# A change to a kernel

A Trainium2 kernel in raw Bass. Each change is traced through the code before it is run; then its result is given, and at the end why.

## The inputs

From the reference program:

~~~python
kernel_name = 'mk_adj_resnorm_d4_adj_r2_d854c2'
~~~

The reference program's inputs, by name, type and shape:

~~~text
x: float32 [64, 128, 256]
adj: int32 [128, 128]
L0_gnn_W: float32 [256, 256]
L0_gnn_a_src: float32 [256]
L0_gnn_a_dst: float32 [256]
L1_gnn_Wq: float32 [256, 256]
L1_gnn_bq: float32 [256]
L1_gnn_Wk: float32 [256, 256]
L1_gnn_bk: float32 [256]
L1_gnn_Wv: float32 [256, 256]
L1_gnn_bv: float32 [256]
L1_gnn_Wo: float32 [256, 256]
L1_gnn_bo: float32 [256]
L2_gnn_W_heads: float32 [4, 256, 256]
L2_gnn_a_heads: float32 [4, 512]
L2_gnn_W_out: float32 [1024, 256]
L2_gnn_a_out: float32 [512]
L2_gnn_w1: float32 [256, 256]
L2_gnn_b1: float32 [256]
L2_gnn_w2: float32 [256, 256]
L2_gnn_b2: float32 [256]
L2_gnn_ln_gamma: float32 [256]
L2_gnn_ln_beta: float32 [256]
L3_gnn_W: float32 [256, 512]
L3_gnn_b: float32 [256]
~~~

## The kernel

This version passes the check below. Parts that the changes do not touch are left out, as marked.

~~~python
from contextlib import ExitStack
import numpy as np
import concourse.bass as bass
from concourse import mybir
F32 = mybir.dt.float32
F32R = mybir.dt.float32r
I32 = mybir.dt.int32
ALU = mybir.AluOpType
ACT = mybir.ActivationFunctionType
AX = mybir.AxisListType.X
P = 128
D = 256
C = D // P
G = 2
H1 = 8
DH = D // H1
R = P // DH
H2 = 4
MASK = -1.0e9
EPS = 1e-5
SLOPE0, SLOPE2 = 0.2, 0.01
SCALE = 1.0 / float(np.sqrt(DH))
_COLS = [("W0", C * (D + 2)), ("Wq", C * D), ("Wk", C * D), ("Wv", C * D), ("Wo", C * D),
         ("Wh", H2 * C * D), ("Wout", H2 * C * (D + 2)), ("w1", C * D), ("w2", C * D),
         ("W3", C * 2 * D), ("Wa", C * P), ("adjT", P)]
OFF = {}
WTOT = 0
for _n, _w in _COLS:
    OFF[_n] = (WTOT, WTOT + _w)
    WTOT += _w
_ROWS = ["bo", "b2", "gamma", "beta", "b3"]
def build(nc, x_n, x_t, weights, adj, adj_t, att_rows, rows, cols, out):
    B = x_n.shape[0]
    NG = B // G
    xn_v = x_n.rearrange("(g b) n d -> g n b d", b=G)
    out_v = out.rearrange("(g b) n d -> g n b d", b=G)
    with ExitStack() as ctx:
        def sb(name, shape, dt=F32):
            return ctx.enter_context(nc.sbuf_tensor(name, shape, dt))
        def sem(name):
            return ctx.enter_context(nc.semaphore(name))
        ps = ctx.enter_context(nc.psum_tensor("ps", [P, 8, 512], F32))
        w_hi = sb("w_hi", [P, WTOT], F32R)
        w_lo = sb("w_lo", [P, WTOT], F32R)
        rowsb = sb("rowsb", [P, len(_ROWS), D])
        colsb = sb("colsb", [P, 4, C])
# ... lines 47 to 64 left out
        def both(name, *dims):
            return view(w_hi, name, *dims), view(w_lo, name, *dims)
        W0, Wq, Wk, Wv, Wo = both("W0", C, D + 2), both("Wq", C, D), both("Wk", C, D), both("Wv", C, D), both("Wo", C, D)
        WH, WOUT = both("Wh", H2, C, D), both("Wout", H2 * C, D + 2)
        W1, W2, W3, WA = both("w1", C, D), both("w2", C, D), both("W3", C, 2 * D), both("Wa", C, P)
        ADJT = view(w_hi, "adjT")
        row = {n: rowsb[:, k, :].unsqueeze(1).to_broadcast([P, G, D]) for k, n in enumerate(_ROWS)}
        BQ, BK, BV, B1 = range(4)
        xn = sb("xn", [P, G, D])
        xt = sb("xt", [P, C, G * P])
# ... lines 75 to 77 left out
        with nc.sbuf_tensor("w_raw", [P, WTOT], F32) as w_raw:
# ... lines 79 to 81 left out
        wh = sb("wh_hi", [P, G, D], F32R), sb("wh_lo", [P, G, D], F32R)
# ... lines 83 to 87 left out
        oT = sb("oT_hi", [P, C, G * P], F32R), sb("oT_lo", [P, C, G * P], F32R)
# ... lines 89 to 96 left out
        xb = sb("xb", [P, G, D])
        x2 = sb("x2_hi", [P, G, D], F32R), sb("x2_lo", [P, G, D], F32R)
# ... lines 99 to 103 left out
        wh3 = x2
# ... lines 105 to 107 left out
        ob = sb("ob", [P, G, D])
# ... lines 109 to 121 left out
            p2_ps p2_hi p2_lo g_ps g_hi g_lo h_ps h_e h_e1 h_f h_hi h_lo wh3_ps wh3_hi wh3_lo ec3
            z3_ps g3_m g3_d g3_t g3_w g3_p g3_r p3_ps p3_hi p3_lo av3_ps o3_e o3_e1 o3_z o3
            oT_ps oT_hi oT_lo ob f1_ps hid_hi hid_f hid_lo f2_ps y2 n2_st n2_mv n2_ve n2_rs n2 n2g y3
            n3_st n3_mv n3_ve n3_rs x3 x3T_ps x3T_hi x3T_lo x3d mm_ps x3m mj_hi mj_lo am_ps
            y4 n4_st n4_mv n4_ve n4_rs x4 out""".split()
        S = {n: sem("s_" + n) for n in names}
        def three(pe, dst, a, b, start, stop):
            nc.tensor.matmul(dst, a[0], b[1], start=start, stop=False)
            nc.tensor.matmul(dst, a[1], b[0], start=False, stop=False)
            return nc.tensor.matmul(dst, a[0], b[0], start=False, stop=stop)
        def part(pair, *idx):
            return pair[0][idx], pair[1][idx]
        def f(ap):
            return ap.bitcast(F32)
        ALL = slice(None)
        def node(b):
            return slice(b * P, (b + 1) * P)
        def steps(front, back):
            f_names = ["x0", "wh", "g0a", "g0b", "g0c", "pt0", "av0", "n0", "x1T", "qk", "v",
                       "sA", "sB", "pA", "pB", "oA", "sC", "sD", "pC", "pD", "oB", "wo", "n1"]
            b_names = ["x2T", "er", "g2a", "g2b", "g2c", "g2d", "gx", "hT0", "hT1", "hT2", "hT3", "wh3",
                       "g3a", "g3b", "g3c", "pt3", "av3", "oT", "f1", "f2", "n2", "n3", "x3T", "mm", "am", "n4"]
            return ([("f", n) for n in f_names] if front else []) + ([("b", n) for n in b_names] if back else [])
        def run(table, i_front, i_back):
            for side, n in steps(i_front is not None, i_back is not None):
                if n in table:
                    table[n](i_front if side == "f" else i_back)
        block = ctx.enter_context(nc.Block())
        @block.sync
        def _(sp):
            for src, dst in ((weights, w_raw), (rows, rowsb), (cols, colsb), (adj, adj_i), (adj_t, adjt_i)):
                sp.dma_start(dst[:], src).then_inc(S["prep_dma"], 16)
            sp.dma_start(m2[:].rearrange("p g h n -> p (g h n)"), att_rows[:, 0:G * H2 * P]).then_inc(S["prep_dma"], 16)
            sp.dma_start(t2[:].rearrange("p g h n -> p (g h n)"), att_rows[:, G * H2 * P:2 * G * H2 * P]).then_inc(S["prep_dma"], 16)
            sp.dma_start(he[:].rearrange("p g n -> p (g n)"), att_rows[:, 2 * G * H2 * P:]).then_inc(S["prep_dma"], 16)
            def x0(i):
                sp.dma_start(xt[:].rearrange("p c n -> p (c n)"), x_t[i]).then_inc(S["xt_in"], 16)
                sp.dma_start(xn[:], xn_v[i]).then_inc(S["x_in"], 16)
            def x0_next(i):
                sp.wait_ge(S["xt_hi"], i + 1)
                sp.wait_ge(S["xt_lo"], i + 1)
                sp.dma_start(xt[:].rearrange("p c n -> p (c n)"), x_t[i + 1]).then_inc(S["xt_in"], 16)
                sp.wait_ge(S["x2T_ps"], i + 1)
                sp.wait_ge(S["x2_hi"], i + 1)
                sp.wait_ge(S["x2_lo"], i + 1)
                sp.wait_ge(S["xb"], i + 1)
                sp.dma_start(xn[:], xn_v[i + 1]).then_inc(S["x_in"], 16)
            def stack(i):
                for name, pair, dst, order in (("q", qq, qs, (0, 0, 1)), ("k", kk, ks, (0, 1, 0))):
                    sp.wait_ge(S[name + "_hi"], C * (i + 1))
                    sp.wait_ge(S[name + "_lo"], C * (i + 1))
                    for j, which in enumerate(order):
                        for r in range(R):
                            sp.dma_start(f(dst[DH * j:DH * (j + 1), r]), f(pair[which][DH * r:DH * (r + 1)])) \
                              .then_inc(S[name + "_stack"], 16)
            def store(i):
                sp.wait_ge(S["x4"], G * (i + 1))
                sp.dma_start(out_v[i], ob[:]).then_inc(S["out"], 16)
            x0(0)
            with_loop(nc, sp, NG, {"qk": stack, "n4": store}, run, after_load=x0_next)
            sp.wait_ge(S["out"], 16 * NG)
        @block.gpsimd
        def _(pool):
            nc.gpsimd.memset(ident[:], 0.0).then_inc(S["prep_id"], 1)
            nc.gpsimd.memset(eps_t[:], EPS).then_inc(S["prep_id"], 1)
            nc.gpsimd.memset(pow_t[:], -0.5).then_inc(S["prep_id"], 1)
            pool.wait_ge(S["prep_id"], 3)
            nc.gpsimd.affine_select(out=ident[:], in_=ident[:], compare_op=ALU.not_equal, fill=1.0, base=0,
                                    pattern=[[-1, P]], channel_multiplier=1).then_inc(S["prep_id"], 1)
            pool.wait_ge(S["prep"], 1)
            def rsqrt(i, n, mv, ve, rs):
                pool.wait_ge(S[n + "_mv"], G * (i + 1))
                nc.gpsimd.tensor_tensor(ve, mv[:, :, 1], eps_t[:], ALU.add).then_inc(S[n + "_ve"], 1)
                pool.wait_ge(S[n + "_ve"], i + 1)
                nc.gpsimd.tensor_tensor(rs, ve, pow_t[:], ALU.pow).then_inc(S[n + "_rs"], 1)
            def x0(i):
                pool.wait_ge(S["xt_hi"], i + 1)
                nc.gpsimd.tensor_tensor(xT[1][:], xt[:], f(xT[0][:]), ALU.subtract).then_inc(S["xt_lo"], 1)
            def n0(i):
                rsqrt(i, "n0", f_mv[:, 0], f_ve[:, 0], f_rs[:, 0])
            def x1T(i):
                pool.wait_ge(S["x1"], G * (i + 1))
                nc.gpsimd.tensor_tensor(xr[:], xn[:], row["bo"], ALU.add).then_inc(S["xr"], 1)
            def norm_probs(u):
                def fn(i):
                    pool.wait_ge(S["s_p"], R * (4 * i + u + 1))
                    pool.wait_ge(S["s_rec"], 4 * i + u + 1)
                    nc.gpsimd.tensor_tensor(sm[:, u % 2], sm[:, u % 2], s1rec[:, u % 2].unsqueeze(2).to_broadcast([P, R, P]),
                                            ALU.mult).then_inc(S["s_pn"], 1)
                return fn
            def n1(i):
                rsqrt(i, "n1", f_mv[:, 1], f_ve[:, 1], f_rs[:, 1])
            def x2T(i):
                pool.wait_ge(S["x2"], G * (i + 1))
                nc.gpsimd.tensor_tensor(xb[:], xn[:], row["beta"], ALU.add).then_inc(S["xb"], 1)
                pool.wait_ge(S["x2_hi"], i + 1)
                nc.gpsimd.tensor_tensor(x2[1][:], xn[:], f(x2[0][:]), ALU.subtract).then_inc(S["x2_lo"], 1)
            def g2c(i):
                for b in range(G):
                    pool.wait_ge(S["g2_p"], H2 * (G * i + b + 1))
                    pool.wait_ge(S["g2_r"], G * i + b + 1)
                    nc.gpsimd.tensor_tensor(t2[:, b], t2[:, b], b_small[:, 7, b].unsqueeze(2).to_broadcast([P, H2, P]),
                                            ALU.mult).then_inc(S["g2_pn"], 1)
            def h_low(h):
                def fn(i):
                    pool.wait_ge(S["h_hi"], H2 * i + h + 1)
                    nc.gpsimd.tensor_tensor(hT[1][:, h], hf[:, h % 2].rearrange("p (c n) -> p c n", c=C), f(hT[0][:, h]),
                                            ALU.subtract).then_inc(S["h_lo"], 1)
                return fn
            def oT_(i):
                pool.wait_ge(S["oT_ps"], i + 1)
                nc.gpsimd.tensor_tensor(ob[:], ob[:], row["b2"], ALU.add).then_inc(S["ob"], 1)
            def n2(i):
                rsqrt(i, "n2", b_mv[:, 0], b_ve[:, 0], b_rs[:, 0])
                pool.wait_ge(S["n2"], G * (i + 1))
                nc.gpsimd.tensor_tensor(ob[:], ob[:], row["gamma"], ALU.mult).then_inc(S["n2g"], 1)
                pool.wait_ge(S["n2g"], i + 1)
                nc.gpsimd.tensor_tensor(ob[:], ob[:], xb[:], ALU.add).then_inc(S["y3"], 1)
            def n3(i):
                rsqrt(i, "n3", b_mv[:, 1], b_ve[:, 1], b_rs[:, 1])
            def x3T(i):
                pool.wait_ge(S["x3"], G * (i + 1))
                nc.gpsimd.tensor_tensor(x3d[:], ob[:], row["b3"], ALU.add).then_inc(S["x3d"], 1)
            def n4(i):
                rsqrt(i, "n4", b_mv[:, 2], b_ve[:, 2], b_rs[:, 2])
            with_loop(nc, pool, NG, {
                "x0": x0, "n0": n0, "x1T": x1T, "pA": norm_probs(0), "pB": norm_probs(1), "pC": norm_probs(2),
                "pD": norm_probs(3), "n1": n1, "x2T": x2T, "g2c": g2c, "hT0": h_low(0), "hT1": h_low(1),
                "hT2": h_low(2), "hT3": h_low(3), "oT": oT_, "n2": n2, "n3": n3, "x3T": x3T, "n4": n4}, run)
        @block.scalar
        def _(act):
            act.wait_ge(S["prep"], 1)
            def high(name, count, dst, src, ready, func=ACT.Identity, **kw):
                act.wait_ge(S[ready], count)
                nc.scalar.activation(dst, src, func, **kw).then_inc(S[name], 1)
            def whh(i, n, pair, bank0):
                for b in range(G):
                    high(n + "_hi", G * i + b + 1, pair[0][:, b], ps[:, bank0 + b, 0:D], n + "_ps")
            def scaled(i, n, small, m, t, slope, T, b=0, G_=1):
                act.wait_ge(S[n + "_d"], 6 * (G_ * i + b + 1))
                for k in range(T):
                    nc.scalar.activation(t[:, k], m[:, k], ACT.Identity, bias=small(5)[:, k:k + 1], scale=slope) \
                      .then_inc(S[n + "_t"], 1)
            def exps(i, n, small, m, t, T, b=0, G_=1):
                for k in range(T):
                    act.wait_ge(S[n + "_w"], T * (G_ * i + b) + k + 1)
                    nc.scalar.activation(t[:, k], m[:, k], ACT.Exp, accum_out=small(6)[:, k:k + 1]) \
                      .then_inc(S[n + "_p"], 1)
            s0 = lambda j: f_small[:, j]
            s3 = lambda j: c_small[:, j]
            def wh_(i):
                whh(i, "wh", wh, 0)
            def g0b(i):
                scaled(i, "g0", s0, m0, t0, SLOPE0, G)
            def g0c(i):
                exps(i, "g0", s0, m0, t0, G)
            def pt0(i):
                high("p0_hi", i + 1, p0[0][:].rearrange("p g n -> p (g n)"), ps[:, 3, 0:G * P], "p0_ps")
            def x1T(i):
                high("x1T_hi", i + 1, xT[0][:].rearrange("p c n -> p (c n)"), ps[:, 2, :], "x1T_ps")
            def qk(i):
                for n, pair, bank, bias in (("q", qq, 3, BQ), ("k", kk, 0, BK)):
                    for t in range(C):
                        high(n + "_hi", C * (i + 1), pair[0][:, t], ps[:, bank, t * G * P:(t + 1) * G * P], n + "_ps",
                             bias=colsb[:, bias, t:t + 1])
            def v(i):
                high("v_hi", G * (i + 1), val[0][:].rearrange("p g d -> p (g d)"), ps[:, 1, :], "v_ps")
            def probs(u):
                def fn(i):
                    act.wait_ge(S["sneg"], 4 * i + u + 1)
                    for r in range(R):
                        nc.scalar.activation(sm[:, u % 2, r], sm[:, u % 2, r], ACT.Exp, bias=s1neg[:, u % 2, r:r + 1],
                                             scale=SCALE, accum_out=s1sum[:, u % 2, r:r + 1]).then_inc(S["s_p"], 1)
                return fn
            def probsT(u):
                def fn(i):
                    high("p1_hi", 4 * i + u + 1, pT[0][:, u % 2], ps[:, u % 2, :], "p1_ps")
                return fn
            def heads_out(t):
                def fn(i):
                    act.wait_ge(S["o_ps"], 4 * i + G * (t + 1))
                    for r in range(R):
                        q = slice(DH * r, DH * (r + 1))
                        nc.scalar.activation(oT[0][q, t].rearrange("p (g n) -> p g n", g=G), ps[q, 0:G, r * P:(r + 1) * P],
                                             ACT.Identity, bias=colsb[q, BV, t:t + 1]).then_inc(S["o_hi"], 1)
                return fn
            def both_(*fns):
                def fn(i):
                    for g in fns:
                        g(i)
                return fn
            def x2T(i):
                act.wait_ge(S["x2"], G * (i + 1))
                nc.scalar.activation(x2[0][:], xn[:], ACT.Identity).then_inc(S["x2_hi"], 1)
                high("x2T_hi", i + 1, bT[0][:].rearrange("p c n -> p (c n)"), ps[:, 4, :], "x2T_ps")
            def g2b(i):
                for b in range(G):
                    scaled(i, "g2", lambda j: b_small[:, j, b], m2[:, b], t2[:, b], SLOPE2, H2, b, G)
            def g2c(i):
                for b in range(G):
                    exps(i, "g2", lambda j: b_small[:, j, b], m2[:, b], t2[:, b], H2, b, G)
            def g2d(i):
                for b in range(G):
                    high("p2_hi", G * i + b + 1, p2[0][:, b], ps[:, 6 + b, :], "p2_ps")
            def gx(i):
                for b in range(G):
                    for c in range(C):
                        high("g_hi", C * (G * i + b) + c + 1, hT[0][:, :, c, node(b)],
                             ps[:, 4 + 2 * b + c, :].rearrange("p (h n) -> p h n", h=H2), "g_ps")
            def hT_(h):
                def fn(i):
                    high("h_e", H2 * i + h + 1, he[:, h % 2], ps[:, 4 + h, :], "h_ps", ACT.Exp)
                    act.wait_ge(S["h_f"], H2 * i + h + 1)
                    nc.scalar.activation(hT[0][:, h].rearrange("p c n -> p (c n)"), hf[:, h % 2], ACT.Identity) \
                      .then_inc(S["h_hi"], 1)
                return fn
            def wh3_(i):
                whh(i, "wh3", wh3, 4)
            def g3b(i):
                scaled(i, "g3", s3, m3, t3, SLOPE2, G)
            def g3c(i):
                exps(i, "g3", s3, m3, t3, G)
            def pt3(i):
                high("p3_hi", i + 1, p3[0][:].rearrange("p g n -> p (g n)"), ps[:, 7, 0:G * P], "p3_ps")
            def av3(i):
                act.wait_ge(S["g3_r"], i + 1)
                for b in range(G):
                    high("o3_e", G * (i + 1), oe[:, b], ps[:, 4, b * D:(b + 1) * D], "av3_ps", ACT.Exp,
                         scale=c_small[:, 7, b:b + 1])
            def oT_(i):
                high("oT_hi", i + 1, bT[0][:].rearrange("p c n -> p (c n)"), ps[:, 5, :], "oT_ps")
            def f1(i):
                for t in range(C):
                    high("hid_hi", C * (i + 1), hid[0][:, t], ps[:, 6, t * G * P:(t + 1) * G * P], "f1_ps", ACT.Relu,
                         bias=colsb[:, B1, t:t + 1])
            def x3T(i):
                high("x3T_hi", i + 1, bT[0][:].rearrange("p c n -> p (c n)"), ps[:, 4, :], "x3T_ps")
            def mm(i):
                for b in range(G):
                    high("mj_hi", G * i + b + 1, mj[0][:, b], ps[:, 5 + b, D:2 * D], "mm_ps")
            with_loop(nc, act, NG, {
                "wh": wh_, "g0b": g0b, "g0c": g0c, "pt0": pt0, "x1T": x1T, "qk": qk, "v": v,
                "sA": probs(0), "sB": probs(1), "sC": probs(2), "sD": probs(3),
                "pA": probsT(0), "pB": probsT(1), "pC": probsT(2), "pD": probsT(3),
                "oA": heads_out(0), "oB": heads_out(1),
                "x2T": x2T, "g2b": g2b, "g2c": g2c, "g2d": g2d, "gx": gx, "hT0": hT_(0), "hT1": hT_(1),
                "hT2": hT_(2), "hT3": hT_(3), "wh3": wh3_, "g3b": g3b, "g3c": g3c, "pt3": pt3, "av3": av3,
                "oT": oT_, "f1": f1, "x3T": x3T, "mm": mm}, run)
        @block.vector
        def _(dve):
            V = nc.vector
            dve.wait_ge(S["prep_dma"], 16 * 8)
            chain = [0]
            def link(ins):
                chain[0] += 1
                ins.then_inc(S["prep_w"], 1)
                dve.wait_ge(S["prep_w"], chain[0])
            rows0 = m2[:].rearrange("p g h n -> p (g h n)"), t2[:].rearrange("p g h n -> p (g h n)"), he[:].rearrange("p g n -> p (g n)")
            def att(k):
                per = G * H2 * P // D
                return rows0[k // per][:, (k % per) * D:(k % per + 1) * D]
            scr = hf[:, 0, 0:D]
            raw0, rawo = view(w_raw, "W0", C, D + 2), view(w_raw, "Wout", H2 * C, D + 2)
            rawh, rawa = view(w_raw, "Wh", H2, C, D), view(w_raw, "Wa", C, P)
            def product(weight, k, dst):
                link(V.tensor_tensor_reduce(out=scr, in0=weight, in1=att(k), scale=1.0, scalar=0.0, op0=ALU.mult,
                                            op1=ALU.add, accum_out=dst))
# ... lines 389 to 409 left out
            V.memset(c_small[:], 0.0).then_inc(S["prep"], 1)
            def low(name, count, dst, src, high_, ready, hi_count=None):
                dve.wait_ge(S[ready], count if hi_count is None else hi_count)
                V.tensor_tensor(dst, src, f(high_), ALU.subtract).then_inc(S[name], 1)
            def edge_columns(i, n, ec, pair, bank0, e_name):
                for b in range(G):
                    dve.wait_ge(S[n + "_hi"], G * i + b + 1)
                    V.tensor_copy(ec[:, b], ps[:, bank0 + b, D:D + 2]).then_inc(S[e_name], 1)
                for b in range(G):
                    low(n + "_lo", G * i + b + 1, pair[1][:, b], ps[:, bank0 + b, 0:D], pair[0][:, b], n + "_hi")
# ... lines 420 to 442 left out
            def stats(i, n, src, bn, mv):
                for b in range(G):
                    V.bn_stats(bn[:, b], src[:, b]).then_inc(S[n + "_st"], 1)
                for b in range(G):
                    dve.wait_ge(S["prep"], 1)
                    dve.wait_ge(S[n + "_st"], G * i + b + 1)
                    V.bn_aggr(mv[:, b], bn[:, b]).then_inc(S[n + "_mv"], 1)
            def normed(i, n, name, dst, mv, rs):
                dve.wait_ge(S[n + "_rs"], i + 1)
                dve.wait_ge(S[n + "_mv"], G * (i + 1))
                for b in range(G):
                    V.tensor_scalar(dst[:, b], dst[:, b], mv[:, b, 0:1], rs[:, b:b + 1], ALU.subtract, ALU.mult) \
                     .then_inc(S[name], 1)
            s0 = lambda j: f_small[:, j]
            s3 = lambda j: c_small[:, j]
            def x0(i):
                dve.wait_ge(S["xt_in"], 16 * (i + 1))
                V.tensor_copy(xT[0][:], xt[:]).then_inc(S["xt_hi"], 1)
            def wh_(i):
                edge_columns(i, "wh", ec0, wh, 0, "ec0")
            def g0a(i):
                dve.wait_ge(S["z0_ps"], i + 1)
                dve.wait_ge(S["ec0"], G * (i + 1))
                front_of_softmax(i, "g0", s0, ps[:, 2, 0:G * P].rearrange("p (g n) -> p g n", g=G), mask, m0[:],
                                 ec0[:, :, 0], SLOPE0, G)
            def g0b(i):
                larger(i, "g0", s0, m0, t0, G)
            def g0c(i):
                dve.wait_ge(S["g0_p"], G * (i + 1))
                V.reciprocal(s0(7), s0(6)).then_inc(S["g0_r"], 1)
                dve.wait_ge(S["g0_r"], 2 * i + 1)
                V.tensor_scalar(s0(7), s0(7), valid[:, 1:2], None, ALU.mult).then_inc(S["g0_r"], 1)
            def pt0(i):
                low("p0_lo", i + 1, p0[1][:].rearrange("p g n -> p (g n)"), ps[:, 3, 0:G * P],
                    p0[0][:].rearrange("p g n -> p (g n)"), "p0_hi")
# ... lines 478 to 484 left out
            def n0(i):
                dve.wait_ge(S["y0"], G * (i + 1))
                stats(i, "n0", xn, f_bn[:, 0], f_mv[:, 0])
                normed(i, "n0", "x1", xn, f_mv[:, 0], f_rs[:, 0])
            def x1T(i):
                low("x1T_lo", i + 1, xT[1][:].rearrange("p c n -> p (c n)"), ps[:, 2, :],
                    xT[0][:].rearrange("p c n -> p (c n)"), "x1T_hi")
            def qk(i):
                for n, pair, bank, bias in (("q", qq, 3, BQ), ("k", kk, 0, BK)):
                    dve.wait_ge(S[n + "_hi"], C * (i + 1))
# ... lines 495 to 498 left out
            def v(i):
                low("v_lo", i + 1, val[1][:].rearrange("p g d -> p (g d)"), ps[:, 1, :],
                    val[0][:].rearrange("p g d -> p (g d)"), "v_hi")
            def scores(u):
                def fn(i):
                    w = u % 2
                    dve.wait_ge(S["s_ps"], 4 * i + u + 1)
                    V.tensor_tensor(sm[:, w], ps[:, 2 + w, :].rearrange("p (r n) -> p r n", r=R),
                                    mask[:].unsqueeze(1).to_broadcast([P, R, P]), ALU.add).then_inc(S["sm"], 1)
                    dve.wait_ge(S["sm"], 4 * i + u + 1)
                    V.tensor_reduce(s1max[:, w], sm[:, w], AX, ALU.max).then_inc(S["smax"], 1)
                    dve.wait_ge(S["smax"], 4 * i + u + 1)
                    V.tensor_scalar(s1neg[:, w], s1max[:, w], -SCALE, None, ALU.mult).then_inc(S["sneg"], 1)
                return fn
            def sums(u):
                def fn(i):
                    w = u % 2
                    dve.wait_ge(S["s_p"], R * (4 * i + u + 1))
                    V.reciprocal(s1rec[:, w], s1sum[:, w]).then_inc(S["s_rec0"], 1)
                    dve.wait_ge(S["s_rec0"], 4 * i + u + 1)
                    V.tensor_scalar(s1rec[:, w], s1rec[:, w], valid[:, 2:3], None, ALU.mult).then_inc(S["s_rec"], 1)
                    low("p1_lo", 4 * i + u + 1, pT[1][:, w], ps[:, w, :], pT[0][:, w], "p1_hi")
                return fn
            def heads_out(t):
                def fn(i):
                    for r in range(R):
                        q = slice(DH * r, DH * (r + 1))
                        dve.wait_ge(S["o_hi"], C * R * i + R * t + r + 1)
                        V.scalar_tensor_tensor(oT[1][q, t].rearrange("p (g n) -> p g n", g=G), ps[q, 0:G, r * P:(r + 1) * P],
                                               colsb[q, BV, t:t + 1], f(oT[0][q, t].rearrange("p (g n) -> p g n", g=G)),
                                               ALU.add, ALU.subtract).then_inc(S["o_lo"], 1)
                return fn
            def wo(i):
                dve.wait_ge(S["wo_ps"], i + 1)
                dve.wait_ge(S["xr"], i + 1)
                V.tensor_tensor(xn[:].rearrange("p g d -> p (g d)"), ps[:, 2, :], xr[:].rearrange("p g d -> p (g d)"), ALU.add) \
                 .then_inc(S["y1"], 1)
            def n1(i):
                dve.wait_ge(S["y1"], i + 1)
                stats(i, "n1", xn, f_bn[:, 1], f_mv[:, 1])
                normed(i, "n1", "x2", xn, f_mv[:, 1], f_rs[:, 1])
            def x2T(i):
                low("x2T_lo", i + 1, bT[1][:].rearrange("p c n -> p (c n)"), ps[:, 4, :],
                    bT[0][:].rearrange("p c n -> p (c n)"), "x2T_hi")
            def er(i):
                dve.wait_ge(S["er_ps"], i + 1)
                V.tensor_copy(eT[:], ps[0:2 * H2, 5, 0:G * P]).then_inc(S["eT"], 1)
                dve.wait_ge(S["ec_ps"], i + 1)
                V.tensor_copy(ec2[:], ps[:, 6, 0:G * 2 * H2].rearrange("p (g e) -> p g e", g=G)).then_inc(S["ec2"], 1)
            def g2a(i):
                dve.wait_ge(S["ec2"], i + 1)
                for b in range(G):
                    dve.wait_ge(S["z2_ps"], G * i + b + 1)
                    front_of_softmax(G * i + b, "g2", lambda j: b_small[:, j, b],
                                     ps[:, 4 + b, :].rearrange("p (h n) -> p h n", h=H2), mask2, m2[:, b],
                                     ec2[:, b, 0:H2], SLOPE2, H2)
            def g2b(i):
                for b in range(G):
                    larger(G * i + b, "g2", lambda j: b_small[:, j, b], m2[:, b], t2[:, b], H2)
            def g2c(i):
                for b in range(G):
                    dve.wait_ge(S["g2_p"], H2 * (G * i + b + 1))
                    V.reciprocal(b_small[:, 7, b], b_small[:, 6, b]).then_inc(S["g2_r"], 1)
            def g2d(i):
                for b in range(G):
                    low("p2_lo", G * i + b + 1, p2[1][:, b], ps[:, 6 + b, :], p2[0][:, b], "p2_hi")
            def gx(i):
                for b in range(G):
                    for c in range(C):
                        low("g_lo", C * (G * i + b) + c + 1, hT[1][:, :, c, node(b)],
                            ps[:, 4 + 2 * b + c, :].rearrange("p (h n) -> p h n", h=H2), hT[0][:, :, c, node(b)], "g_hi")
            def hT_(h):
                def fn(i):
                    k = H2 * i + h + 1
                    dve.wait_ge(S["h_e"], k)
                    V.tensor_scalar(he[:, h % 2], he[:, h % 2], 1.0, -1.0, ALU.min, ALU.add).then_inc(S["h_e1"], 1)
                    dve.wait_ge(S["h_e1"], k)
                    if h >= 2:
                        dve.wait_ge(S["h_lo"], k - 2)
                    V.scalar_tensor_tensor(hf[:, h % 2], ps[:, 4 + h, :], 0.0, he[:, h % 2], ALU.max, ALU.add) \
                     .then_inc(S["h_f"], 1)
                return fn
            def wh3_(i):
                edge_columns(i, "wh3", ec3, wh3, 4, "ec3")
            def g3a(i):
                dve.wait_ge(S["z3_ps"], i + 1)
                dve.wait_ge(S["ec3"], G * (i + 1))
                front_of_softmax(i, "g3", s3, ps[:, 6, 0:G * P].rearrange("p (g n) -> p g n", g=G), mask2, m3[:],
                                 ec3[:, :, 0], SLOPE2, G)
            def g3b(i):
                larger(i, "g3", s3, m3, t3, G)
            def g3c(i):
                dve.wait_ge(S["g3_p"], G * (i + 1))
                V.reciprocal(s3(7), s3(6)).then_inc(S["g3_r"], 1)
            def pt3(i):
                low("p3_lo", i + 1, p3[1][:].rearrange("p g n -> p (g n)"), ps[:, 7, 0:G * P],
                    p3[0][:].rearrange("p g n -> p (g n)"), "p3_hi")
            def av3(i):
                dve.wait_ge(S["g3_r"], i + 1)
                dve.wait_ge(S["o3_e"], G * (i + 1))
                for b in range(G):
                    V.tensor_scalar(ob[:, b], ps[:, 4, b * D:(b + 1) * D], s3(7)[:, b:b + 1], 0.0, ALU.mult, ALU.max) \
                     .then_inc(S["o3_z"], 1)
                V.tensor_scalar(oe[:], oe[:], 1.0, -1.0, ALU.min, ALU.add).then_inc(S["o3_e1"], 1)
                dve.wait_ge(S["o3_e1"], i + 1)
                dve.wait_ge(S["o3_z"], G * (i + 1))
                V.tensor_tensor(ob[:], ob[:], oe[:], ALU.add).then_inc(S["o3"], 1)
            def oT_(i):
                low("oT_lo", i + 1, bT[1][:].rearrange("p c n -> p (c n)"), ps[:, 5, :],
                    bT[0][:].rearrange("p c n -> p (c n)"), "oT_hi")
            def f1(i):
                dve.wait_ge(S["hid_hi"], C * (i + 1))
                for t in range(C):
                    V.tensor_scalar(hidf[:, t], ps[:, 6, t * G * P:(t + 1) * G * P], colsb[:, B1, t:t + 1], 0.0,
                                    ALU.add, ALU.max).then_inc(S["hid_f"], 1)
                for t in range(C):
                    dve.wait_ge(S["hid_f"], C * i + t + 1)
                    low("hid_lo", C * i + t + 1, hid[1][:, t], hidf[:, t], hid[0][:, t], "hid_hi")
            def f2(i):
                dve.wait_ge(S["f2_ps"], i + 1)
                dve.wait_ge(S["ob"], i + 1)
                V.tensor_tensor(ob[:].rearrange("p g d -> p (g d)"), ps[:, 7, :], ob[:].rearrange("p g d -> p (g d)"), ALU.add) \
                 .then_inc(S["y2"], 1)
            def n2(i):
                dve.wait_ge(S["y2"], i + 1)
                stats(i, "n2", ob, b_bn[:, 0], b_mv[:, 0])
                normed(i, "n2", "n2", ob, b_mv[:, 0], b_rs[:, 0])
            def n3(i):
                dve.wait_ge(S["y3"], i + 1)
                stats(i, "n3", ob, b_bn[:, 1], b_mv[:, 1])
                normed(i, "n3", "x3", ob, b_mv[:, 1], b_rs[:, 1])
            def x3T(i):
                low("x3T_lo", i + 1, bT[1][:].rearrange("p c n -> p (c n)"), ps[:, 4, :],
                    bT[0][:].rearrange("p c n -> p (c n)"), "x3T_hi")
            def mm(i):
                dve.wait_ge(S["x3d"], i + 1)
                for b in range(G):
                    dve.wait_ge(S["mj_hi"], G * i + b + 1)
                    V.scalar_tensor_tensor(x3d[:, b], ps[:, 5 + b, 0:D], deg[:], x3d[:, b], ALU.mult, ALU.add) \
                     .then_inc(S["x3m"], 1)
                    low("mj_lo", G * i + b + 1, mj[1][:, b], ps[:, 5 + b, D:2 * D], mj[0][:, b], "mj_hi")
            def am(i):
                dve.wait_ge(S["x3m"], G * (i + 1))
                dve.wait_ge(S["am_ps"], i + 1)
                V.tensor_tensor(ob[:].rearrange("p g d -> p (g d)"), ps[:, 7, :], x3d[:].rearrange("p g d -> p (g d)"), ALU.add) \
                 .then_inc(S["y4"], 1)
            def n4(i):
                dve.wait_ge(S["y4"], i + 1)
                stats(i, "n4", ob, b_bn[:, 2], b_mv[:, 2])
                normed(i, "n4", "x4", ob, b_mv[:, 2], b_rs[:, 2])
            with_loop(nc, dve, NG, {
                "x0": x0, "wh": wh_, "g0a": g0a, "g0b": g0b, "g0c": g0c, "pt0": pt0, "av0": av0, "n0": n0, "x1T": x1T,
                "qk": qk, "v": v, "sA": scores(0), "sB": scores(1), "sC": scores(2), "sD": scores(3),
                "pA": sums(0), "pB": sums(1), "pC": sums(2), "pD": sums(3), "oA": heads_out(0), "oB": heads_out(1),
                "wo": wo, "n1": n1,
                "x2T": x2T, "er": er, "g2a": g2a, "g2b": g2b, "g2c": g2c, "g2d": g2d, "gx": gx,
                "hT0": hT_(0), "hT1": hT_(1), "hT2": hT_(2), "hT3": hT_(3), "wh3": wh3_,
                "g3a": g3a, "g3b": g3b, "g3c": g3c, "pt3": pt3, "av3": av3, "oT": oT_, "f1": f1, "f2": f2,
                "n2": n2, "n3": n3, "x3T": x3T, "mm": mm, "am": am, "n4": n4}, run, last_store=lambda i: None)
        @block.tensor
        def _(pe):
            T_ = nc.tensor
            pe.wait_ge(S["prep"], 1)
            def transposes(src, bank):
                for b in range(G):
                    for c in range(C):
                        last = T_.transpose(ps[:, bank, (c * G + b) * P:(c * G + b + 1) * P], src[:, b, c * P:(c + 1) * P], ident[:])
                return last
            def natural(bank, off, width, xt_, b, w, stop_chunks=C):
                for c in range(C):
                    last = three(pe, ps[:, bank, off:off + width], part(xt_, ALL, c, node(b)), part(w, ALL, c, slice(0, width)),
                                 c == 0, c == C - 1)
                return last
            def transposed(bank, t, w, xt_):
                for c in range(C):
                    last = three(pe, ps[:, bank, t * G * P:(t + 1) * G * P], part(w, ALL, c, slice(t * P, (t + 1) * P)),
                                 part(xt_, ALL, c), c == 0, c == C - 1)
                return last
            def spread(bank, off, col):
                return T_.transpose(ps[:, bank, off:off + P], col.to_broadcast([P, P]), ident[:])
            def wh_(i):
                pe.wait_ge(S["xt_lo"], i + 1)
                for b in range(G):
                    natural(b, 0, D + 2, xT, b, W0).then_inc(S["wh_ps"], 1)
            def g0a(i):
                pe.wait_ge(S["ec0"], G * (i + 1))
                for b in range(G):
                    last = spread(2, b * P, ec0[:, b, 1:2])
                last.then_inc(S["z0_ps"], 1)
            def pt0(i):
                pe.wait_ge(S["g0_p"], G * (i + 1))
                for b in range(G):
                    last = T_.transpose(ps[:, 3, b * P:(b + 1) * P], t0[:, b], ident[:])
                last.then_inc(S["p0_ps"], 1)
            def av0(i):
                pe.wait_ge(S["p0_lo"], i + 1)
                pe.wait_ge(S["wh_lo"], G * (i + 1))
                for b in range(G):
                    three(pe, ps[:, b, 0:D], part(p0, ALL, b), part(wh, ALL, b), True, True).then_inc(S["av0_ps"], 1)
            def x1T(i):
                pe.wait_ge(S["x1"], G * (i + 1))
                transposes(xn, 2).then_inc(S["x1T_ps"], 1)
            def qk(i):
                pe.wait_ge(S["x1T_lo"], i + 1)
                for n, w, bank in (("q", Wq, 3), ("k", Wk, 0)):
                    for t in range(C):
                        transposed(bank, t, w, xT).then_inc(S[n + "_ps"], 1)
            def v(i):
                for b in range(G):
                    natural(1, b * D, D, xT, b, Wv).then_inc(S["v_ps"], 1)
            def scores(u):
                t, b = divmod(u, G)
                def fn(i):
                    if u == 0:
                        pe.wait_ge(S["q_stack"], 16 * 3 * R * (i + 1))
                        pe.wait_ge(S["k_stack"], 16 * 3 * R * (i + 1))
                    else:
                        if u >= 2:
                            pe.wait_ge(S["sm"], 4 * i + u - 1)
                    for r in range(R):
                        last = T_.matmul(ps[:, 2 + u % 2, r * P:(r + 1) * P], qs[:, r, t, node(b)], ks[:, r, t, node(b)],
                                         start=True, stop=True)
                    last.then_inc(S["s_ps"], 1)
                return fn
            def probsT(u):
                t, b = divmod(u, G)
                def fn(i):
                    pe.wait_ge(S["s_pn"], 4 * i + u + 1)
                    if u == 1:
                        pe.wait_ge(S["v_lo"], i + 1)
                    if u >= 2:
                        pe.wait_ge(S["o_lo"], C * R * i + R * t)
                    for r in range(R):
                        last = T_.transpose(ps[:, b, r * P:(r + 1) * P], sm[:, u % 2, r], ident[:])
                    last.then_inc(S["p1_ps"], 1)
                return fn
            def heads(t):
                def fn(i):
                    pe.wait_ge(S["v_lo"], i + 1)
                    for b in range(G):
                        u = G * t + b
                        pe.wait_ge(S["p1_lo"], 4 * i + u + 1)
                        three(pe, ps[:, b, :], part(val, ALL, b, slice(t * P, (t + 1) * P)), part(pT, ALL, u % 2), True, True) \
                            .then_inc(S["o_ps"], 1)
                return fn
            def wo(i):
                pe.wait_ge(S["o_lo"], C * R * (i + 1))
                for b in range(G):
                    last = natural(2, b * D, D, oT, b, Wo)
                last.then_inc(S["wo_ps"], 1)
            def x2T(i):
                pe.wait_ge(S["x2"], G * (i + 1))
                transposes(xn, 4).then_inc(S["x2T_ps"], 1)
            def er(i):
                pe.wait_ge(S["x2T_lo"], i + 1)
                for c in range(C):
# ... lines 755 to 760 left out
                last.then_inc(S["ec_ps"], 1)
            def g2a(i):
                pe.wait_ge(S["ec2"], i + 1)
                for b in range(G):
                    for h in range(H2):
                        last = spread(4 + b, h * P, ec2[:, b, H2 + h:H2 + h + 1])
                    last.then_inc(S["z2_ps"], 1)
            def g2d(i):
                for b in range(G):
                    pe.wait_ge(S["g2_pn"], G * i + b + 1)
                    for h in range(H2):
                        last = T_.transpose(ps[:, 6 + b, h * P:(h + 1) * P], t2[:, b, h], ident[:])
                    last.then_inc(S["p2_ps"], 1)
            def gx(i):
                pe.wait_ge(S["x2_lo"], i + 1)
                pe.wait_ge(S["g2_m"], G * (i + 1))
                for b in range(G):
# ... lines 778 to 781 left out
            def hT_(h):
                def fn(i):
                    if h == 0:
                        pe.wait_ge(S["g_lo"], G * C * (i + 1))
                    for t in range(C):
                        for c in range(C):
                            last = three(pe, ps[:, 4 + h, t * G * P:(t + 1) * G * P], part(WH, ALL, h, c, slice(t * P, (t + 1) * P)),
                                         part(hT, ALL, h, c), c == 0, c == C - 1)
                    last.then_inc(S["h_ps"], 1)
                return fn
            def wh3_(i):
                pe.wait_ge(S["h_f"], H2 * i + 2)
                for b in range(G):
# ... lines 795 to 799 left out
                    last.then_inc(S["wh3_ps"], 1)
            def g3a(i):
                pe.wait_ge(S["ec3"], G * (i + 1))
                for b in range(G):
                    last = spread(6, b * P, ec3[:, b, 1:2])
                last.then_inc(S["z3_ps"], 1)
            def pt3(i):
                pe.wait_ge(S["g3_p"], G * (i + 1))
                for b in range(G):
                    last = T_.transpose(ps[:, 7, b * P:(b + 1) * P], t3[:, b], ident[:])
                last.then_inc(S["p3_ps"], 1)
            def av3(i):
                pe.wait_ge(S["p3_lo"], i + 1)
                pe.wait_ge(S["wh3_lo"], G * (i + 1))
                for b in range(G):
                    three(pe, ps[:, 4, b * D:(b + 1) * D], part(p3, ALL, b), part(wh3, ALL, b), True, True).then_inc(S["av3_ps"], 1)
            def oT_(i):
                pe.wait_ge(S["o3"], i + 1)
                transposes(ob, 5).then_inc(S["oT_ps"], 1)
            def f1(i):
                pe.wait_ge(S["oT_lo"], i + 1)
                for t in range(C):
                    transposed(6, t, W1, bT).then_inc(S["f1_ps"], 1)
            def f2(i):
                pe.wait_ge(S["hid_lo"], C * (i + 1))
                for b in range(G):
                    last = natural(7, b * D, D, hid, b, W2)
                last.then_inc(S["f2_ps"], 1)
            def x3T(i):
                pe.wait_ge(S["x3"], G * (i + 1))
                transposes(ob, 4).then_inc(S["x3T_ps"], 1)
            def mm(i):
                pe.wait_ge(S["x3T_lo"], i + 1)
                for b in range(G):
                    natural(5 + b, 0, 2 * D, bT, b, W3).then_inc(S["mm_ps"], 1)
            def am(i):
                for b in range(G):
                    pe.wait_ge(S["mj_lo"], G * i + b + 1)
                    T_.matmul(ps[:, 7, b * D:(b + 1) * D], ADJT, mj[1][:, b], start=True, stop=False)
                    last = T_.matmul(ps[:, 7, b * D:(b + 1) * D], ADJT, mj[0][:, b], start=False, stop=True)
                last.then_inc(S["am_ps"], 1)
            with_loop(nc, pe, NG, {
                "wh": wh_, "g0a": g0a, "pt0": pt0, "av0": av0, "x1T": x1T, "qk": qk, "v": v,
                "sA": scores(0), "sB": scores(1), "sC": scores(2), "sD": scores(3),
                "pA": probsT(0), "pB": probsT(1), "pC": probsT(2), "pD": probsT(3), "oA": heads(0), "oB": heads(1), "wo": wo,
                "x2T": x2T, "er": er, "g2a": g2a, "g2d": g2d, "gx": gx, "hT0": hT_(0), "hT1": hT_(1), "hT2": hT_(2),
                "hT3": hT_(3), "wh3": wh3_, "g3a": g3a, "pt3": pt3, "av3": av3, "oT": oT_, "f1": f1, "f2": f2,
                "x3T": x3T, "mm": mm, "am": am}, run)
def with_loop(nc, eng, NG, table, run, after_load=None, last_store=None):
    with eng.Fori(0, NG - 1) as i:
        run(table, i, i)
        if after_load:
            after_load(i)
    run(table, NG - 1, NG - 1)
def kernel(**inputs):
    import concourse.bacc as bacc
    from concourse.bass_utils import run_bass_kernel_spmd
    a = {k: np.asarray(v) for k, v in inputs.items()}
    x = a["x"]
    B = x.shape[0]
    NG = B // G
    def chunks(w):
        return w.reshape(-1, P, w.shape[1]).transpose(1, 0, 2)
    def padded(w):
        v = np.zeros((P, w.shape[0] // P, D + 2), np.float32)
        v[:, :, 0:D] = chunks(w)
        return v
    heads = a["L2_gnn_W_heads"]
    w3 = np.concatenate([a["L3_gnn_W"][:, :D].T, a["L3_gnn_W"][:, D:].T], axis=1)
    parts = {"W0": padded(a["L0_gnn_W"]), "Wq": chunks(a["L1_gnn_Wq"].T), "Wk": chunks(a["L1_gnn_Wk"].T),
             "Wv": chunks(a["L1_gnn_Wv"].T), "Wo": chunks(a["L1_gnn_Wo"].T),
             "Wh": chunks(heads.reshape(H2 * D, D)), "Wout": padded(a["L2_gnn_W_out"]), "w1": chunks(a["L2_gnn_w1"]),
             "w2": chunks(a["L2_gnn_w2"]), "W3": chunks(w3), "Wa": np.zeros((P, C * P), np.float32),
             "adjT": np.zeros((P, P), np.float32)}
    weights = np.concatenate([parts[n].reshape(P, -1) for n, _ in _COLS], axis=1)
    att = np.concatenate([a["L0_gnn_a_src"], a["L0_gnn_a_dst"], a["L2_gnn_a_out"], a["L2_gnn_a_heads"].reshape(-1)])
    rows = np.stack([a["L1_gnn_bo"], a["L2_gnn_b2"], a["L2_gnn_ln_gamma"], a["L2_gnn_ln_beta"], a["L3_gnn_b"]])
    cols = np.stack([a[n].reshape(C, P).T for n in ("L1_gnn_bq", "L1_gnn_bk", "L1_gnn_bv", "L2_gnn_b1")], axis=1)
    arrays = {
        "x_n": x,
        "x_t": x.reshape(NG, G, P, C, P).transpose(0, 4, 3, 1, 2).reshape(NG, P, C * G * P),
        "weights": weights, "adj": a["adj"], "adj_t": a["adj"].T,
        "att_rows": np.broadcast_to(att, (P, att.size)), "rows": np.broadcast_to(rows, (P,) + rows.shape), "cols": cols,
    }
    nc = bacc.Bacc("TRN2", target_bir_lowering=False, num_devices=1)
    args, feed = [], {}
    for name, v in arrays.items():
        v = np.ascontiguousarray(v)
        feed[f"in_{name}"] = v
        args.append(nc.dram_tensor(f"in_{name}", v.shape, mybir.dt.from_np(v.dtype), kind="ExternalInput").ap())
    out = nc.dram_tensor("out_x", x.shape, F32, kind="ExternalOutput").ap()
    build(nc, *args, out)
    r = run_bass_kernel_spmd(nc, [feed], core_ids=[0])
    return r.results[0]["out_x"]
~~~

## The check

Each version is built for the chip and then run in the instruction-level simulator with its race detector on. The run must end, and the outputs must be finite and agree with the reference within bounds. A version can fail by a data race, a semaphore race, a deadlock, NaN or inf, wrong values, a read of memory that it has not written, or a refusal by the build. The simulator fills memory that was never written with NaN and refuses most reads of bytes that still belong to an earlier tile.

## Change 1, to the kernel above

~~~diff
--- before.py
+++ after.py
@@ -28,6 +28,10 @@
 for _n, _w in _COLS:
     OFF[_n] = (WTOT, WTOT + _w)
     WTOT += _w
+ORDER = [tuple(x.split(":")) for x in """
+    b:x2T f:x0 b:er f:wh b:g2a f:g0a b:g2b f:g0b b:g2c f:g0c b:g2d f:pt0 b:gx f:av0 b:hT0 f:n0 b:hT1
+    f:x1T b:hT2 f:qk b:hT3 b:wh3 f:sA b:g3a f:sB b:g3b f:v b:g3c f:pA b:pt3 f:pB b:av3 f:oA b:oT f:sC
+    b:f1 f:sD b:f2 f:pC b:n2 f:pD b:n3 f:oB b:x3T f:wo b:mm f:n1 b:am b:n4""".split()]
 _ROWS = ["bo", "b2", "gamma", "beta", "b3"]
 def build(nc, x_n, x_t, weights, adj, adj_t, att_rows, rows, cols, out):
     B = x_n.shape[0]
@@ -134,18 +138,20 @@
         def f(ap):
             return ap.bitcast(F32)
         ALL = slice(None)
+        def first(i):
+            return type(i) is int and i == 0
         def node(b):
             return slice(b * P, (b + 1) * P)
-        def steps(front, back):
-            f_names = ["x0", "wh", "g0a", "g0b", "g0c", "pt0", "av0", "n0", "x1T", "qk", "v",
-                       "sA", "sB", "pA", "pB", "oA", "sC", "sD", "pC", "pD", "oB", "wo", "n1"]
-            b_names = ["x2T", "er", "g2a", "g2b", "g2c", "g2d", "gx", "hT0", "hT1", "hT2", "hT3", "wh3",
-                       "g3a", "g3b", "g3c", "pt3", "av3", "oT", "f1", "f2", "n2", "n3", "x3T", "mm", "am", "n4"]
-            return ([("f", n) for n in f_names] if front else []) + ([("b", n) for n in b_names] if back else [])
         def run(table, i_front, i_back):
-            for side, n in steps(i_front is not None, i_back is not None):
-                if n in table:
-                    table[n](i_front if side == "f" else i_back)
+            for side, n in ORDER:
+                i = i_front if side == "f" else i_back
+                if i is not None and n in table:
+                    table[n](i)
+        def rounds(eng, table):
+            run(table, 0, None)
+            with eng.Fori(1, NG) as i:
+                run(table, i, i - 1)
+            run(table, None, NG - 1)
         block = ctx.enter_context(nc.Block())
         @block.sync
         def _(sp):
@@ -154,18 +160,16 @@
             sp.dma_start(m2[:].rearrange("p g h n -> p (g h n)"), att_rows[:, 0:G * H2 * P]).then_inc(S["prep_dma"], 16)
             sp.dma_start(t2[:].rearrange("p g h n -> p (g h n)"), att_rows[:, G * H2 * P:2 * G * H2 * P]).then_inc(S["prep_dma"], 16)
             sp.dma_start(he[:].rearrange("p g n -> p (g n)"), att_rows[:, 2 * G * H2 * P:]).then_inc(S["prep_dma"], 16)
-            def x0(i):
+            def load_xt(i):
+                if not first(i):
+                    sp.wait_ge(S["xt_hi"], i)
+                    sp.wait_ge(S["xt_lo"], i)
                 sp.dma_start(xt[:].rearrange("p c n -> p (c n)"), x_t[i]).then_inc(S["xt_in"], 16)
+            def load_x(i):
+                if not first(i):
+                    for n in ("x2T_ps", "x2_hi", "x2_lo", "xb"):
+                        sp.wait_ge(S[n], i)
                 sp.dma_start(xn[:], xn_v[i]).then_inc(S["x_in"], 16)
-            def x0_next(i):
-                sp.wait_ge(S["xt_hi"], i + 1)
-                sp.wait_ge(S["xt_lo"], i + 1)
-                sp.dma_start(xt[:].rearrange("p c n -> p (c n)"), x_t[i + 1]).then_inc(S["xt_in"], 16)
-                sp.wait_ge(S["x2T_ps"], i + 1)
-                sp.wait_ge(S["x2_hi"], i + 1)
-                sp.wait_ge(S["x2_lo"], i + 1)
-                sp.wait_ge(S["xb"], i + 1)
-                sp.dma_start(xn[:], xn_v[i + 1]).then_inc(S["x_in"], 16)
             def stack(i):
                 for name, pair, dst, order in (("q", qq, qs, (0, 0, 1)), ("k", kk, ks, (0, 1, 0))):
                     sp.wait_ge(S[name + "_hi"], C * (i + 1))
@@ -177,9 +181,19 @@
             def store(i):
                 sp.wait_ge(S["x4"], G * (i + 1))
                 sp.dma_start(out_v[i], ob[:]).then_inc(S["out"], 16)
-            x0(0)
-            with_loop(nc, sp, NG, {"qk": stack, "n4": store}, run, after_load=x0_next)
-            sp.wait_ge(S["out"], 16 * NG)
+            sp.sem_inc(S["out"], 16)
+            for i in range(2):
+                load_xt(i)
+                load_x(i)
+                stack(i)
+            with sp.Fori(2, NG) as i:
+                load_xt(i)
+                store(i - 2)
+                load_x(i)
+                stack(i)
+            store(NG - 2)
+            store(NG - 1)
+            sp.wait_ge(S["out"], 16 * (NG + 1))
         @block.gpsimd
         def _(pool):
             nc.gpsimd.memset(ident[:], 0.0).then_inc(S["prep_id"], 1)
@@ -244,10 +258,10 @@
                 nc.gpsimd.tensor_tensor(x3d[:], ob[:], row["b3"], ALU.add).then_inc(S["x3d"], 1)
             def n4(i):
                 rsqrt(i, "n4", b_mv[:, 2], b_ve[:, 2], b_rs[:, 2])
-            with_loop(nc, pool, NG, {
+            rounds(pool, {
                 "x0": x0, "n0": n0, "x1T": x1T, "pA": norm_probs(0), "pB": norm_probs(1), "pC": norm_probs(2),
                 "pD": norm_probs(3), "n1": n1, "x2T": x2T, "g2c": g2c, "hT0": h_low(0), "hT1": h_low(1),
-                "hT2": h_low(2), "hT3": h_low(3), "oT": oT_, "n2": n2, "n3": n3, "x3T": x3T, "n4": n4}, run)
+                "hT2": h_low(2), "hT3": h_low(3), "oT": oT_, "n2": n2, "n3": n3, "x3T": x3T, "n4": n4})
         @block.scalar
         def _(act):
             act.wait_ge(S["prep"], 1)
@@ -359,14 +373,14 @@
             def mm(i):
                 for b in range(G):
                     high("mj_hi", G * i + b + 1, mj[0][:, b], ps[:, 5 + b, D:2 * D], "mm_ps")
-            with_loop(nc, act, NG, {
+            rounds(act, {
                 "wh": wh_, "g0b": g0b, "g0c": g0c, "pt0": pt0, "x1T": x1T, "qk": qk, "v": v,
                 "sA": probs(0), "sB": probs(1), "sC": probs(2), "sD": probs(3),
                 "pA": probsT(0), "pB": probsT(1), "pC": probsT(2), "pD": probsT(3),
                 "oA": heads_out(0), "oB": heads_out(1),
                 "x2T": x2T, "g2b": g2b, "g2c": g2c, "g2d": g2d, "gx": gx, "hT0": hT_(0), "hT1": hT_(1),
                 "hT2": hT_(2), "hT3": hT_(3), "wh3": wh3_, "g3b": g3b, "g3c": g3c, "pt3": pt3, "av3": av3,
-                "oT": oT_, "f1": f1, "x3T": x3T, "mm": mm}, run)
+                "oT": oT_, "f1": f1, "x3T": x3T, "mm": mm})
         @block.vector
         def _(dve):
             V = nc.vector
@@ -594,6 +608,7 @@
                 low("p3_lo", i + 1, p3[1][:].rearrange("p g n -> p (g n)"), ps[:, 7, 0:G * P],
                     p3[0][:].rearrange("p g n -> p (g n)"), "p3_hi")
             def av3(i):
+                dve.wait_ge(S["out"], 16 * (i + 1))
                 dve.wait_ge(S["g3_r"], i + 1)
                 dve.wait_ge(S["o3_e"], G * (i + 1))
                 for b in range(G):
@@ -646,7 +661,7 @@
                 dve.wait_ge(S["y4"], i + 1)
                 stats(i, "n4", ob, b_bn[:, 2], b_mv[:, 2])
                 normed(i, "n4", "x4", ob, b_mv[:, 2], b_rs[:, 2])
-            with_loop(nc, dve, NG, {
+            rounds(dve, {
                 "x0": x0, "wh": wh_, "g0a": g0a, "g0b": g0b, "g0c": g0c, "pt0": pt0, "av0": av0, "n0": n0, "x1T": x1T,
                 "qk": qk, "v": v, "sA": scores(0), "sB": scores(1), "sC": scores(2), "sD": scores(3),
                 "pA": sums(0), "pB": sums(1), "pC": sums(2), "pD": sums(3), "oA": heads_out(0), "oB": heads_out(1),
@@ -654,7 +669,7 @@
                 "x2T": x2T, "er": er, "g2a": g2a, "g2b": g2b, "g2c": g2c, "g2d": g2d, "gx": gx,
                 "hT0": hT_(0), "hT1": hT_(1), "hT2": hT_(2), "hT3": hT_(3), "wh3": wh3_,
                 "g3a": g3a, "g3b": g3b, "g3c": g3c, "pt3": pt3, "av3": av3, "oT": oT_, "f1": f1, "f2": f2,
-                "n2": n2, "n3": n3, "x3T": x3T, "mm": mm, "am": am, "n4": n4}, run, last_store=lambda i: None)
+                "n2": n2, "n3": n3, "x3T": x3T, "mm": mm, "am": am, "n4": n4})
         @block.tensor
         def _(pe):
             T_ = nc.tensor
@@ -838,19 +853,13 @@
                     T_.matmul(ps[:, 7, b * D:(b + 1) * D], ADJT, mj[1][:, b], start=True, stop=False)
                     last = T_.matmul(ps[:, 7, b * D:(b + 1) * D], ADJT, mj[0][:, b], start=False, stop=True)
                 last.then_inc(S["am_ps"], 1)
-            with_loop(nc, pe, NG, {
+            rounds(pe, {
                 "wh": wh_, "g0a": g0a, "pt0": pt0, "av0": av0, "x1T": x1T, "qk": qk, "v": v,
                 "sA": scores(0), "sB": scores(1), "sC": scores(2), "sD": scores(3),
                 "pA": probsT(0), "pB": probsT(1), "pC": probsT(2), "pD": probsT(3), "oA": heads(0), "oB": heads(1), "wo": wo,
                 "x2T": x2T, "er": er, "g2a": g2a, "g2d": g2d, "gx": gx, "hT0": hT_(0), "hT1": hT_(1), "hT2": hT_(2),
                 "hT3": hT_(3), "wh3": wh3_, "g3a": g3a, "pt3": pt3, "av3": av3, "oT": oT_, "f1": f1, "f2": f2,
-                "x3T": x3T, "mm": mm, "am": am}, run)
-def with_loop(nc, eng, NG, table, run, after_load=None, last_store=None):
-    with eng.Fori(0, NG - 1) as i:
-        run(table, i, i)
-        if after_load:
-            after_load(i)
-    run(table, NG - 1, NG - 1)
+                "x3T": x3T, "mm": mm, "am": am})
 def kernel(**inputs):
     import concourse.bacc as bacc
     from concourse.bass_utils import run_bass_kernel_spmd
~~~

### Trace

1. Hunks in order.
 - `ORDER` is added: one list of `b:`/`f:` steps; in the front, `v` moves behind `sA`, `sB`.
 - `steps` goes; `run` walks `ORDER`; `rounds` runs (0, None), then (i, i-1), then (None, NG-1). `first` is added.
 - SP: `x0`/`x0_next` become `load_xt`/`load_x` (`xt`, `xn`; `xt_in`, `x_in`); `sp.sem_inc(S["out"], 16)` is added; `store` lags two groups; the final wait is 16*(NG+1).
 - Pool, ACT, DVE and PE call `rounds`; `with_loop` goes.
 - DVE `av3` gains `dve.wait_ge(S["out"], 16 * (i + 1))`, guarding `ob`.

2. Step counts. Does `ORDER` keep each side's own order? Back: x2T er g2a g2b g2c g2d gx hT0-3 wh3 g3a g3b g3c pt3 av3 oT f1 f2 n2 n3 x3T mm am n4, all 26 in the old order. Front: x0 wh g0a g0b g0c pt0 av0 n0 x1T qk sA sB v pA pB oA sC sD pC pD oB wo n1, 23 names. Only `v` moves. Every compute engine walks the same list, so a wait is safe from a cycle if its producer stands in an earlier step, or in the same step with no wait inside that step leading back to it.

3. `v` after `sB`. PE `v` reads `xT` and writes bank 1. `sA` and `sB` write banks 2 and 3, so the banks differ. `xT` is not rewritten until `x0` of the next group. Bank 1 is next written by `probsT(1)`, which has `pe.wait_ge(S["v_lo"], i + 1)`; `heads` waits on `v_lo` too. `sB` overwrites bank 3, which held q: before it PE waits `q_stack` 16*3*R*(i+1), and SP started those DMAs after `q_hi` and `q_lo`, so both readers are done. k in bank 0 is covered by `k_stack` before `pA`. No backward wait arises.

4. PSUM between sides. The printed front uses banks 0-3, the printed back 4-7, so overlapped readers and writers meet on no bank. Round edge: PE starts round i with `x2T(i-1)`, waiting `x2` >= G*i. DVE posts that in `n1(i-1)`, after `oB` (waited `o_hi`) and `wo`. Hence `wh(i)` onto bank 0 comes after all readers of front i-1.

5. Back banks at the edge. In round i `x2T(i-1)` writes bank 4, last used by `x3T(i-2)`; PE `mm(i-2)` waited `x3T_lo`, which follows `x3T_hi`. `er` writes 5 and 6, last read in `mm(i-2)`: `er` waits `x2T_lo`, posted by DVE after its `am(i-2)` and `n4(i-2)`. Bank 7, read by DVE for `y4`, is covered by the same wait before `g2d`. These close without relying on the front having separated the groups.

6. Shared SBUF. `bT` is rewritten by `x2T(i-1)` after `x2T_ps`, which PE posts after the matmuls of `mm(i-2)`; the TensorE page states that matmuls complete in program order. `xT[0]` is written by DVE `x0(i)` after DVE `x2T(i-1)` waited `x2T_hi`, hence after PE finished `v(i-1)`; `xT[1]` follows `xt_hi`. `x2` (also `wh3`): ACT `x2T(i-1)` waits `x2` >= G*i, from `n1(i-1)`, which in round i-1 stands after `av3(i-2)`; DVE there waited `o3_e`, thus `av3_ps`, so PE's last read of `wh3` is past. `x3d` is rewritten by Pool after `x3` of its group, behind DVE `am` of the earlier one. `xb` is written and read by Pool only, and Pool waits for its own `n2g` before the read and for its own `n3_ve` before the next write. Aliases in the lines left out (99-103, 105-107) cannot be seen.

7. `xn`. `load_x(1)` waits `x2T_ps`, `x2_hi`, `x2_lo`, `xb` >= 1: the PE, ACT and both Pool reads in `x2T` of group 0. A middle trip i=5 waits 5, meaning groups 0..4. DVE wrote `xn` in `n1` before those readers. The consumer's wait in `av0` is left out; its `x_in` count of 16 per group is unchanged. `load_xt(i)` waits `xt_hi`, `xt_lo` >= i, the two readers of `xt`. Closed.

8. SP against the others. Could SP's order loop back? i=1: `load_xt(1)` comes after `stack(0)`, which needs round 0 `qk`; DVE `x0(1)` needs it in round 1. `load_x(1)` needs round 1 `x2T`. i=2: `load_xt(2)` needs `x0(1)`; `store(0)` needs `x4` >= 2, from `n4(0)` at the end of round 1; `load_x(2)` needs round 2 `x2T`; `stack(2)` needs round 2 `qk`. Round 2's `x0(2)` needs only `load_xt(2)`, which is ahead of the store. At i=NG-1 the last trip stores NG-3, then stacks; `store(NG-2)` waits round NG-1's `n4`, and `store(NG-1)` the last round's. No cycle.

9. `out`. Does each wait have one meaning? `av3(0)` wants 16: only `sem_inc` can have given it, since `store(0)` needs `x4` of group 0, after `av3(0)`. `av3(1)` wants 32: `store(0)` in full, started at SP trip 2 without needing anything of round 2 but `load_xt(2)`. `av3(2)` wants 48: `store(1)`. `av3(NG-1)` wants 16*NG: `store(NG-2)`. Two stores are never in flight together, as `store(k+1)` needs `av3(k+1)`, which waited for `store(k)`. Final: 16+16*NG. The DMA page asks that a DMA semaphore be 0 at its first DMA use, and here it is 16; the increment is a whole multiple of 16 and is made earlier on the same SP stream, so the counts remain exact. Whether a builder check objects, the Trainium skill does not say.

10. `ob`. Its first writer for a new group is DVE `av3`, behind `out`. Pool's writes and PE's reads follow `o3` or later semaphores. The store reads after `x4`. Nothing in the front touches `ob` in printed lines.

11. Interleaved waits inside a round. DVE `hT2` waits `h_lo` from Pool `hT0`; between them stand `n0`, `x1T`, all earlier in `ORDER`. DVE `n0` waits `n0_rs` from Pool `n0`, and Pool first ends `hT0`, whose `h_hi` needs DVE `h_f` of `hT0`, earlier. PE `wh3` waits `h_f` H2*i+2, DVE `hT1`. `sC` waits `sm` from `sA`. All point backwards in the list.

12. Stack buffers. `stack(i)` rewrites `qs`, `ks` after `q_hi` and `k_hi` of group i, made by ACT `qk(i)` after `q_ps` and `k_ps`, which PE posts behind all scores of i-1. ACT rewrites `qq` after `q_ps(i)`, and PE had waited for the full earlier `q_stack`. `f_bn`, `f_mv`, `f_small` belong to the front, `b_*` and `c_small` to the back, so overlapped statistics do not share.

13. Weighing. No printed line gives an unordered access or a cycle. Riskiest is `ob` rewritten while the lagging store reads it, closed by `dve.wait_ge(S["out"], 16 * (i + 1))` with the initial 16. Remaining doubt lies in hidden aliases and the pre-loaded DMA semaphore. A pass is forecast.

Verdict before the run: it passes the check (chance of passing: 80 in 100).

### Result

The version passed the check.

## Why change 1 passed

A near version failed with a data race:

~~~text
RaceCondition: Single-core race (core 0)
WRITE(ob) without proper synchronization with prior op READ(ob) that updates s_out to 496, but this WRITE only waited on s_out >= 480. The prior op is SDMA packets on HWDGE queue of SP (qSPDynamicHW) engines 0,1,2,3,4,5,6,7,8,9,10,11,12,13,14,15 (#870 on engine 0).
Prior Instruction I-190 :  SP DMACopy wait:S[s_x4]>=62 out=[dt.float32@out_x_set+1966080:[[256, 128], [32768, 2], [1, 256]]] in=[dt.float32@ob_set:[[512, 128], [256, 2], [1, 256]]] queue=qSPDynamicHW mode=Copy oob_is_err=True cce_op=AluOpType.bypass single_packet=False ant_dge_precooked=True  update:S[s_out]+=16
[cut]
~~~

From that version to this one:

~~~diff
--- before.py
+++ after.py
@@ -182,4 +182,5 @@
                 sp.wait_ge(S["x4"], G * (i + 1))
                 sp.dma_start(out_v[i], ob[:]).then_inc(S["out"], 16)
+            sp.sem_inc(S["out"], 16)
             for i in range(2):
                 load_xt(i)
@@ -193,5 +194,5 @@
             store(NG - 2)
             store(NG - 1)
-            sp.wait_ge(S["out"], 16 * NG)
+            sp.wait_ge(S["out"], 16 * (NG + 1))
         @block.gpsimd
         def _(pool):
@@ -608,4 +609,5 @@
                     p3[0][:].rearrange("p g n -> p (g n)"), "p3_hi")
             def av3(i):
+                dve.wait_ge(S["out"], 16 * (i + 1))
                 dve.wait_ge(S["g3_r"], i + 1)
                 dve.wait_ge(S["o3_e"], G * (i + 1))
~~~

The risky place is `ob`. The change lets `store(i - 2)` run a round late on SP, while DVE `av3` of the next group rewrites `ob`. It holds because `av3` begins with `dve.wait_ge(S["out"], 16 * (i + 1))`. `sp.sem_inc(S["out"], 16)` supplies group 0's count, so group k waits for 16 plus the k stores 0 to k-1.

The near version lacks the wait and the credit. Its message names the read by the SP DMACopy waiting `S[s_x4]>=62`: 2*(30+1), so store 30, at element offset 1966080 = 30*65536, taking `s_out` to 16*31 = 496. The unordered WRITE(ob) is likely `av3` of group 31, whose writer the cut message does not name. It is ordered only to 480, 30 stores.

Earlier groups were probably ordered by accident: in round i, `stack(i)` is issued behind `store(i - 2)` on the same queue, and `sA` makes PE wait for it before `av3`. The last round has no front, so no stack DMA follows `store(NG - 2)` there; this fits NG = B // G = 64 // 2 = 32.

The deciding rule, from the message, is that a compute engine's write must be ordered behind the completion of the SP DMA that reads the buffer: by a wait for its count, the writer's own or one that reaches it through another engine, where no later DMA on the queue stands in for it. In the old `with_loop` kernel the store was issued in the same trip as its group, before the stack DMAs of the next.

The trace in hindsight. The forecast was right. Step 9 decided it: it counted `out` as 16, 32, 48 and 16*NG, and the near version's 480 against 496 is the missing link it describes; step 10 correctly names `av3` as the first writer. Step 7 left the `x_in` wait to unseen `av0`, and step 6 left possible aliases to unseen lines. The pass settles for the simulator that the preloaded `out` and the aliases raise no complaint. On a chip the preload stays open, since the DMA page asks for 0 at first DMA use; not run.

To carry over. When a store on SP is deferred past the next group's work, check that a compute engine's first rewrite of its source buffer waits for that store's own completion count, the last round included, where no later DMA on the queue can stand in for it.
